# A change to a kernel

A Trainium2 kernel in Tile for eight cores. Each change is traced through the code before it is run; then its result is given, and at the end why.

## The inputs

From the reference program:

~~~python
kernel_name = 'mk_flamingo_gated_d1_seqx_r4_b375f2'
~~~

The reference program's inputs, by name, type and shape, before any split over the cores:

~~~text
x: bfloat16 [4, 512, 512]
ctx_1024: bfloat16 [4, 512, 256]
g_xattn: bfloat16 [1]
g_ffn: bfloat16 [1]
L0_xattn_in_proj_w: bfloat16 [512, 256]
L0_xattn_conv_w: bfloat16 [512, 4]
L0_xattn_conv_b: bfloat16 [512]
L0_xattn_x_proj_w: bfloat16 [48, 512]
L0_xattn_dt_proj_w: bfloat16 [512, 16]
L0_xattn_dt_proj_b: bfloat16 [512]
L0_xattn_A_log: bfloat16 [512, 16]
L0_xattn_D: bfloat16 [512]
L0_ffn_W1: bfloat16 [7, 512, 512]
L0_ffn_Wg: bfloat16 [7, 512, 512]
L0_ffn_W2: bfloat16 [7, 512, 512]
L0_ffn_Ws1: bfloat16 [512, 512]
L0_ffn_Wsg: bfloat16 [512, 512]
L0_ffn_Ws2: bfloat16 [512, 512]
L0_ffn_gate_w: bfloat16 [512, 7]
L0_ffn_gate_b: bfloat16 [7]
L0_ffn_biases: bfloat16 [7]
~~~

## The kernel

This version passes the check below.

~~~python
import concourse.bass as bass
from concourse import mybir
from concourse.masks import make_identity
from concourse.kernels.custom_comms.mesh import tile_mesh_alltoall_device, tile_mesh_allgather_device
BF = mybir.dt.bfloat16
F32 = mybir.dt.float32
U32 = mybir.dt.uint32
I32 = mybir.dt.int32
ACT = mybir.ActivationFunctionType
ALU = mybir.AluOpType
AX = mybir.AxisListType
GROUPS = [list(range(8))]
B, L, DX, DM, NS, DR = 4, 512, 512, 256, 16, 16
NE = 7
CHUNKS = [(0, 256), (256, 256)]
NR = 4
def input_shard_spec():
    return {
        "ctx_1024": (("core_b", "hbm"), None, None),
        "L0_xattn_dt_proj_w": ("core_a", None),
        "L0_xattn_dt_proj_b": ("core_a",),
        "L0_xattn_A_log": ("core_a", None),
        "L0_xattn_D": ("core_a",),
    }
def kernel(tc, ins, outs):
    nc = tc.nc
    out = outs[0]
    V, S, G, T = nc.vector, nc.scalar, nc.gpsimd, nc.tensor
    from contextlib import ExitStack
    with ExitStack() as es:
        const = es.enter_context(tc.sbuf_pool(name="const", bufs=1))
        work = es.enter_context(tc.sbuf_pool(name="work", bufs=2))
        dram = es.enter_context(tc.tile_pool(name="dram", bufs=1, space=bass.MemoryType.DRAM))
        psm = es.enter_context(tc.psum_pool(name="psm", bufs=1))
        ssm_sb = tc.sbuf_pool(name="ssm_sb", bufs=1)
        sp = ssm_sb.__enter__()
        S.preload_act_table_set("exp_and_others")
        order = tc.manual_schedule()
        order.__enter__()
        ctx_sb = sp.tile([128, 4, DM], BF, name="ctx_sb", tag="cdl", bufs=1)
        w_sb = sp.tile([128, 2, 2, DM], BF, name="w_sb", tag="wsz", bufs=1)
        nc.sync.dma_start(out=w_sb[:], in_=ins["L0_xattn_in_proj_w"][:, :].rearrange("(h p t) d -> p h t d", h=2, t=2))
        S.dma_start(out=ctx_sb[:], in_=ins["ctx_1024"][0].rearrange("(t p) d -> p t d", p=128))
        cw_bf = sp.tile([128, 2, 2, 4], BF, name="cw_bf")
        nc.sync.dma_start(out=cw_bf[:], in_=ins["L0_xattn_conv_w"][:, :].rearrange("(h p t) k -> p h t k", h=2, t=2))
        xp_sb = sp.tile([48, 512], BF, name="xp_sb")
        S.dma_start(out=xp_sb[:], in_=ins["L0_xattn_x_proj_w"][:, :])
        cb_row = sp.tile([128, 512], BF, name="cb_row")
        G.memset(cb_row[:], 0.0)
        nc.sync.dma_start(out=cb_row[0:1, :], in_=ins["L0_xattn_conv_b"][:].unsqueeze(0))
        dtw_sb = sp.tile([128, 2, DR], BF, name="dtw_sb")
        S.dma_start(out=dtw_sb[:], in_=ins["L0_xattn_dt_proj_w"][:, :].rearrange("(p t) r -> p t r", t=2))
        dtwT = sp.tile([DR + 1, 128, 2], BF, name="dtwT")
        nc.sync.dma_start(out=dtwT[DR:DR + 1, :, :].rearrange("o p t -> o (p t)"), in_=ins["L0_xattn_dt_proj_b"][:].unsqueeze(0))
        alog = sp.tile([128, 2, NS], BF, name="alog")
        S.dma_start(out=alog[:], in_=ins["L0_xattn_A_log"][:, :].rearrange("(p t) r -> p t r", t=2))
        bias_bc = const.tile([128, 8], BF, name="bias_bc")
        V.memset(bias_bc[:], -1e30)
        ident = const.tile([128, 128], BF, name="ident")
        make_identity(nc, ident[:])
        pidx_i = const.tile([128, 1], I32, name="pidx_i")
        G.iota(pidx_i[:], pattern=[[0, 1]], base=0, channel_multiplier=1)
        pid = nc.sync.partition_id()
        half_v = nc.vector.partition_id() // 4
        G.dma_start(out=bias_bc[:, 0:NE], in_=ins["L0_ffn_biases"][:].unsqueeze(0).broadcast_to([128, NE]))
        g_bf = const.tile([128, 2], BF, name="g_bf")
        G.dma_start(out=g_bf[:, 0:1], in_=ins["g_xattn"][:].unsqueeze(0).broadcast_to([128, 1]))
        G.dma_start(out=g_bf[:, 1:2], in_=ins["g_ffn"][:].unsqueeze(0).broadcast_to([128, 1]))
        D_bf = sp.tile([128, 2], BF, name="D_bf")
        G.dma_start(out=D_bf[:], in_=ins["L0_xattn_D"][:].rearrange("(p t) -> p t", t=2))
        gb_col = const.tile([NE, 1], BF, name="gb_col")
        G.dma_start(out=gb_col[:], in_=ins["L0_ffn_gate_b"][:].unsqueeze(1))
        gw_sb = sp.tile([128, 4, NE], BF, name="gw_sb")
        G.dma_start(out=gw_sb[:], in_=ins["L0_ffn_gate_w"][:, :].rearrange("(k p) e -> p k e", p=128))
        xflat = ins["x"][:, :, :].rearrange("b l d -> (b l) d")
        z_sb = sp.tile([128, 2, 512], BF, name="z_sb")
        nc.sync.dma_start(out=z_sb[:], in_=xflat[bass.ds((pid % 4) * 512 + (pid // 4) * 256, 256), :].rearrange("(p t) d -> p t d", t=2))
        xt_sb = []
        for c, (l0, Lc) in enumerate(CHUNKS):
            n = Lc // 8
            xt = const.tile([4 * n, 512], BF, name=f"xt{c}")
            for b in range(4):
                nc.sync.dma_start(out=xt[b * n:(b + 1) * n, :], in_=ins["x"][b, bass.ds(l0 + pid * n, n), :])
            xt_sb.append(xt)
        w1s, wgs, w2s = [None] * 8, [None] * 8, [None] * 8
        def load_slot(s, srcs, pool=None, **kw):
            for lst, nm, src in zip((w1s, wgs, w2s), ("w1", "wg", "w2"), srcs):
                t = (pool or const).tile([128, 4, 512], BF, name=f"{nm}_{s}")
                nc.sync.dma_start(out=t[:], in_=src, **kw)
                lst[s] = t
        def load_routed(s, pool=None, **kw):
            e = nc.sync.value_load(bidx[0:1, s:s + 1], min_val=0, max_val=NE - 1)
            load_slot(s, [ins[k][bass.ds(e, 1), :, :].rearrange("o (k p) h -> p (o k) h", p=128) for k in ("L0_ffn_W1", "L0_ffn_Wg", "L0_ffn_W2")], pool, **kw)
        def load_all_weights():
            load_slot(7, [ins[k][:, :].rearrange("(k p) h -> p k h", p=128) for k in ("L0_ffn_Ws1", "L0_ffn_Wsg", "L0_ffn_Ws2")])
            for s in range(NR):
                load_routed(s)
        ssm_ps = tc.psum_pool(name="ssm_ps", bufs=1)
        sps = ssm_ps.__enter__()
        def misc(shape, name, dt=F32, bufs=2):
            return psm.tile(shape, dt, name=name, tag="misc", bufs=bufs)
        mhalf = const.tile([128, 1], F32, name="mhalf")
        V.memset(mhalf[:], -0.5)
        halves = sp.tile([128, 256], BF, name="halves")
        G.memset(halves[:], 0.5)
        xpad = sp.tile([128, 4, 3 + 512], BF, name="xpad")
        V.memset(xpad[:, :, 0:3], 0.0)
        pidx = const.tile([128, 1], F32, name="pidx")
        V.tensor_copy(pidx[:], pidx_i[:])
        I4 = sp.tile([128, 128, 4], BF, name="I4")
        V.tensor_copy(I4[:], ident[:].unsqueeze(2).broadcast_to([128, 128, 4]))
        I16 = sp.tile([128, 128, NS], BF, name="I16")
        G.tensor_copy(I16[:], ident[:].unsqueeze(2).broadcast_to([128, 128, NS]))
        dtlo = []
        for c, (l0, Lc) in enumerate(CHUNKS):
            dl = sp.tile([DR + 1, Lc], BF, name=f"dtlo{c}")
            G.memset(dl[:], 1.0)
            dtlo.append(dl)
        dA_bufs = []
        for i in range(5):
            d = sp.tile([128, 4, 256], F32, name=f"dA{i}")
            G.memset(d[:, :, 0:1], 0.0)
            dA_bufs.append(d)
        diagD = sp.tile([128, 2, 128], BF, name="diagD")
        Dv = sp.tile([128, 2], F32, name="Dv")
        G.tensor_copy(Dv[:], D_bf[:])
        for t in range(2):
            G.tensor_scalar(diagD[:, t, :], ident[:], Dv[:, t:t + 1], None, op0=ALU.mult)
        warm = sp.tile([128, 128], BF, name="warm")
        V.memset(warm[:], 0.0)
        wps = misc([128, 128], "wps")
        for i in range(20):
            T.matmul(wps[:], warm[:], warm[:], start=True, stop=True)
        V.tensor_scalar(cw_bf[:], cw_bf[:], 0.5, None, op0=ALU.mult)
        diagcw = sp.tile([128, 4, 128, 4], BF, name="diagcw", tag="diag", bufs=1)
        def mk_diag(e):
            V.tensor_tensor(diagcw[:, e], I4[:], cw_bf[:, e // 2, e % 2, :].unsqueeze(1).broadcast_to([128, 128, 4]), op=ALU.mult)
        mk_diag(0)
        WT = sp.tile([128, 2, 4, 128], BF, name="WT")
        ctxT = sp.tile([128, 2, 512], BF, name="ctxT")
        for dk in range(2):
            pt = sps.tile([128, 4, 128], BF, name="ptw", tag="dbu", bufs=2)
            for e in range(4):
                T.transpose(pt[:, e, :], w_sb[:, e // 2, e % 2, dk * 128:(dk + 1) * 128], ident[:])
            (S.copy if dk else V.tensor_copy)(WT[:, dk], pt[:])
        for hl_ in range(2):
            pt = misc([128, 2, 2, 128], "pt", BF)
            for q in range(2):
                lt = hl_ * 2 + q
                for dk in range(2):
                    T.transpose(pt[:, dk, q, :], ctx_sb[:, lt, dk * 128:(dk + 1) * 128], ident[:])
            (S.copy if hl_ else V.tensor_copy)(ctxT[:, :, hl_ * 256:hl_ * 256 + 256], pt[:].rearrange("p a b c -> p a (b c)"))
        u = [sp.tile([128, 4, Lc], BF, name=f"u{c}") for c, (l0, Lc) in enumerate(CHUNKS)]
        xips = {}
        def in_proj_mm(c, ep, **kw):
            l0, Lc = CHUNKS[c]
            xp2 = sps.tile([128, 2, Lc], F32, name="xip", **(kw or dict(tag="dbu", bufs=2)))
            for q in range(2):
                for dk in range(2):
                    T.matmul(xp2[:, q, :], WT[:, dk, ep * 2 + q, :], ctxT[:, dk, l0:l0 + Lc], start=(dk == 0), stop=(dk == 1))
            xips[c, ep] = xp2
        def in_proj_ev(c, ep, cp):
            l0, Lc = CHUNKS[c]
            cp(xpad[:, ep * 2:ep * 2 + 2, 3 + l0:3 + l0 + Lc], xips[c, ep][:])
        zst, zrs = [], []
        def z_stats(t):
            st = work.tile([128, 6], F32, name="st")
            V.bn_stats(st[:], z_sb[:, t, :])
            zst.append(st)
        def z_rstd():
            mvs, ves = [], []
            for t in range(2):
                mvs.append(work.tile([128, 2], F32, name="mv"))
                ves.append(work.tile([128, 1], F32, name="zve"))
            for t in range(2):
                V.bn_aggr(mvs[t][:], zst[t][:])
            V.max(bsort[:], bias_bc[:])
            for t in range(2):
                V.tensor_scalar(ves[t][:], mvs[t][:, 1:2], 1e-5, None, op0=ALU.add)
            for t in range(2):
                rs = work.tile([128, 1], F32, name="rs")
                G.tensor_tensor(rs[:], ves[t][:], mhalf[:], op=ALU.pow)
                zrs.append((mvs[t], rs))
            V.max_index(bidx[:], bsort[:], bias_bc[:])
            V.tensor_scalar(thr[:], bsort[:, 2:3], -1.001, None, op0=ALU.add)
            V.tensor_copy(bidx_f[:], bidx[:])
            V.tensor_scalar(cand[:], bsort[:], thr[:], 0.0, op0=ALU.is_ge, op1=ALU.add, accum_out=nact_f[:])
            V.tensor_scalar(sel8[:], bidx_f[0:8, :], pidx[0:8, :], None, op0=ALU.is_equal)
            V.tensor_copy(nact_i[:], nact_f[:])
        xcs = {}
        def conv_mm(c, ep):
            l0, Lc = CHUNKS[c]
            xc = misc([128, 2, Lc], "xc")
            for q in range(2):
                e = ep * 2 + q
                for k in range(4):
                    T.matmul(xc[:, q, :], diagcw[:, e, :, k], xpad[:, e, l0 + k:l0 + k + Lc], start=(k == 0), stop=False)
                T.matmul(xc[:, q, :], cb_row[:, bass.ds((e // 2) * 256 + e % 2, 128, step=2)], halves[:, 0:Lc], start=False, stop=True)
            xcs[c, ep] = xc
        def conv_th(c, ep):
            xc = xcs[c, ep]
            th = work.tile([128, 2, CHUNKS[c][1]], BF, name="th")
            S.activation(th[:], xc[:], ACT.Tanh)
            xcs[c, ep] = xc, th
        def conv_u(c, ep):
            xc, th = xcs[c, ep]
            V.scalar_tensor_tensor(u[c][:, ep * 2:ep * 2 + 2, :], th[:], 1.0, xc[:], op0=ALU.add, op1=ALU.mult)
        for ep in range(2):
            in_proj_mm(0, ep)
            in_proj_ev(0, ep, S.copy if ep else V.tensor_copy)
        xpT = sp.tile([128, 4, 48], BF, name="xpT")
        xq = sps.tile([128, 4, 48], BF, name="xq", tag="y", bufs=1)
        for e in range(4):
            T.transpose(xq[:, e, :], xp_sb[:, bass.ds((e // 2) * 256 + e % 2, 128, step=2)], ident[0:48, 0:48])
        mk_diag(1)
        conv_mm(0, 0)
        An = sp.tile([128, 2, NS], F32, name="An")
        S.activation(An[:], alog[:], ACT.Exp)
        tg = const.tile([128, 2], F32, name="tg")
        S.activation(tg[:], g_bf[:], ACT.Tanh)
        conv_th(0, 0)
        mk_diag(2)
        mk_diag(3)
        conv_mm(0, 1)
        conv_th(0, 1)
        S.preload_act_table_set("natural_log_exp_and_others")
        V.tensor_copy(xpT[:], xq[:])
        dq = sps.tile([DR, 2, 128], BF, name="dq", tag="y", bufs=1)
        for t in range(2):
            T.transpose(dq[:, t, :], dtw_sb[:, t, :], ident[:])
        in_proj_mm(1, 0)
        in_proj_ev(1, 0, S.copy)
        z_stats(0)
        conv_u(0, 0)
        V.tensor_copy(dtwT[0:DR, :, :].rearrange("r p t -> r t p"), dq[:])
        in_proj_mm(1, 1, tag="y", bufs=1)
        z_stats(1)
        conv_u(0, 1)
        bsort = const.tile([128, 8], BF, name="bsort")
        bidx = const.tile([128, 8], U32, name="bidx")
        thr = const.tile([128, 1], F32, name="thr")
        cand = const.tile([128, 8], F32, name="cand")
        nact_f = const.tile([128, 1], F32, name="nact_f")
        nact_i = const.tile([128, 1], I32, name="nact_i")
        bidx_f = const.tile([128, 8], F32, name="bidx_f")
        sel8 = const.tile([8, 8], BF, name="sel8")
        uo, cbc, BT = [], [], []
        a0 = {}
        xds, bts = {}, {}
        def xproj_mm(c):
            l0, Lc = CHUNKS[c]
            xd = misc([48, Lc], "xd")
            for e in range(4):
                T.matmul(xd[:], xpT[:, e, :], u[c][:, e, :], start=(e == 0), stop=(e == 3))
            nq = Lc // 128
            bt = misc([128, nq, NS], "bt")
            for q in range(nq):
                for e in range(4):
                    T.matmul(bt[:, q, :], u[c][:, e, q * 128:(q + 1) * 128], xpT[:, e, 16:32], start=(e == 0), stop=(e == 3))
            xds[c], bts[c] = xd, bt
        def xproj_dtlo(c):
            (S.copy if c else V.tensor_copy)(dtlo[c][0:DR, :], xds[c][0:DR, :])
        crows = []
        def load_c(c, i):
            Lc = CHUNKS[c][1]
            cb_t = sp.tile([128, NS // 2, Lc], BF, name=f"cbc{c}_{i}", tag=f"cbc{(2 * c + i) % 3}", bufs=1)
            nc.sync.dma_start(out=cb_t[:], in_=crows[c][i * 8:(i + 1) * 8, :].unsqueeze(0).broadcast_to([128, NS // 2, Lc]))
            cbc[c].append(cb_t)
        def xproj_bc(c):
            l0, Lc = CHUNKS[c]
            nq = Lc // 128
            bt_sb = sp.tile([128, nq, NS], BF, name=f"BT{c}")
            S.copy(bt_sb[:], bts[c][:])
            BT.append(bt_sb)
            crow = sp.tile([48, Lc], BF, name=f"crow{c}")
            S.copy(crow[32:48, :], xds[c][32:48, :])
            crow_d = dram.tile([NS, Lc], BF, name=f"crow_d{c}")
            nc.sync.dma_start(out=crow_d[:], in_=crow[32:48, :])
            crows.append(crow_d)
            cbc.append([])
            for i in range(2 if c == 0 else 1):
                load_c(c, i)
        def own_u(c):
            o = sp.tile([128, 2, CHUNKS[c][1]], BF, name=f"uo{c}")
            V.tensor_copy(o[:], u[c][:, bass.ds(half_v * 2, 2), :])
            uo.append(o)
        delta, du, duT, dps, xms = [], [], [], [], []
        def dt_mm(c):
            l0, Lc = CHUNKS[c]
            dp = misc([128, 2, Lc], "dp")
            dps.append(dp)
            for t in range(2):
                T.matmul(dp[:, t, :], dtwT[:, :, t], dtlo[c][:], start=True, stop=True)
        def dt_clamp(c):
            l0, Lc = CHUNKS[c]
            xm = sp.tile([128, 2, Lc], F32, name=f"delta{c}", **(dict(tag="cdl", bufs=1) if c else {}))
            xms.append(xm)
            delta.append(xm)
            du.append(sp.tile([128, 2, Lc], BF, name=f"du{c}"))
            duT.append(sp.tile([128, Lc // 128, 2, 128], BF, name=f"duT{c}"))
        def soft_act(c):
            for t in range(2):
                S.activation(xms[c][:, t, :], dps[c][:, t, :], ACT.Abs)
                S.activation(xms[c][:, t, :], xms[c][:, t, :], ACT.Exp, scale=-1.0)
                S.activation(xms[c][:, t, :], xms[c][:, t, :], ACT.Ln, bias=1.0)
        def soft_max(c, t):
            V.scalar_tensor_tensor(delta[c][:, t, :], dps[c][:, t, :], 0.0, xms[c][:, t, :], op0=ALU.max, op1=ALU.add)
        def mk_du(c, t, eng):
            eng.tensor_tensor(du[c][:, t, :], delta[c][:, t, :], uo[c][:, t, :], op=ALU.mult)
        tps_ = {}
        def duT_mm(c, t):
            nq = CHUNKS[c][1] // 128
            tp = misc([128, nq, 128], "tp", BF)
            for q in range(nq):
                T.transpose(tp[:, q, :], du[c][:, t, q * 128:(q + 1) * 128], ident[:])
            tps_[c, t] = tp
        def duT_ev(c, t, cp):
            cp(duT[c][:, :, t, :], tps_[c, t][:])
        def mk_a0(c):
            for t in range(2):
                a = sp.tile([128, NS], BF, name=f"a0_{c}_{t}")
                S.activation(a[:], An[:, t, :], ACT.Exp, scale=delta[c][:, t, 0:1])
                a0[c, t] = a
        db = []
        def alloc_db(c):
            db.append([sp.tile([128, 128, NS], BF, name=f"db{c}_{q}", **(dict(tag="diag", bufs=1) if (c, q) == (1, 0) else {})) for q in range(CHUNKS[c][1] // 128)])
        alloc_db(0)
        def mk_db(c, q, n0, n1, eng):
            eng.tensor_tensor(db[c][q][:, :, n0:n1], I16[:, :, n0:n1], BT[c][:, q, n0:n1].unsqueeze(1).broadcast_to([128, 128, n1 - n0]), op=ALU.mult)
        xproj_mm(0)
        V.tensor_scalar(An[:], An[:], -1.0, None, op0=ALU.mult)
        tgh = const.tile([128, 2], F32, name="tgh")
        V.tensor_scalar(tgh[:], tg[:], 0.5, None, op0=ALU.mult)
        xproj_dtlo(0)
        dt_mm(0)
        xproj_bc(0)
        own_u(0)
        dt_clamp(0)
        z_rstd()
        for g in range(4):
            mk_db(0, 1, 4 * g, 4 * g + 4, G)
        mk_db(0, 0, 0, 4, V)
        soft_act(0)
        soft_max(0, 0)
        mk_du(0, 0, V)
        duT_mm(0, 0)
        soft_max(0, 1)
        duT_ev(0, 0, V.tensor_copy)
        mk_du(0, 1, V)
        sz = sp.tile([128, 2, 512], BF, name="sz", tag="wsz", bufs=1)
        zns, zts = [], []
        znb = []
        def sz_nb(t):
            mv, rs = zrs[t]
            nb = work.tile([128, 1], F32, name="nb")
            V.scalar_tensor_tensor(nb[:], mv[:, 0:1], -1.0, rs[:], op0=ALU.mult, op1=ALU.mult)
            znb.append(nb)
        def sz_norm(t):
            mv, rs = zrs[t]
            nb = znb[t]
            zn = work.tile([128, 512], BF, name="zn")
            S.activation(zn[:], z_sb[:, t, :], ACT.Identity, scale=rs[:], bias=nb[:])
            zns.append(zn)
        def sz_th(t):
            zt = work.tile([128, 512], BF, name="zt")
            S.activation(zt[:], zns[t][:], ACT.Tanh, scale=0.5)
            zts.append(zt)
        def sz_mul(t):
            V.scalar_tensor_tensor(sz[:, t, :], zts[t][:], 1.0, zns[t][:], op0=ALU.add, op1=ALU.mult)
        gwp = const.tile([128, 4, NE], BF, name="gwp")
        def make_gate():
            gq = misc([NE, 4, 128], "gq", BF)
            for kt in range(4):
                T.transpose(gq[:, kt, :], gw_sb[:, kt, :], ident[:])
            gT = sp.tile([NE, 4, 128], BF, name="gT")
            S.copy(gT[:], gq[:])
            gp = misc([128, 4, NE], "gp")
            for kt in range(4):
                T.matmul(gp[:, kt, :], gT[:, kt, :], sel8[0:NE, 0:NE], start=True, stop=True)
            S.copy(gwp[:], gp[:])
        a0h = {}
        GN = 4
        NG = NS // GN
        groups = [(c, t, g) for c in range(len(CHUNKS)) for t in range(2) for g in range(NG)]
        dAs, pbs, hs, hcs, ys, sends, recvs = {}, {}, {}, {}, {}, {}, {}
        def mk_dA(i):
            c, t, g = groups[i]
            Lc = CHUNKS[c][1]
            dA = dA_bufs[i % 5]
            for j in range(GN):
                S.activation(dA[:, j, 1:Lc], delta[c][:, t, 1:Lc], ACT.Exp, scale=An[:, t, g * GN + j:g * GN + j + 1])
            dAs[i] = dA
        def mk_dBu(i):
            c, t, g = groups[i]
            Lc = CHUNKS[c][1]
            nq, per_bank = Lc // 128, 512 // Lc
            pb = sps.tile([128, GN, Lc], F32, name="pb", tag="dbu", bufs=2)
            for j in range(GN // per_bank):
                n0 = g * GN + j * per_bank
                js = slice(j * per_bank, (j + 1) * per_bank)
                for q in range(nq):
                    T.matmul(pb[:, js, q * 128:(q + 1) * 128], duT[c][:, q, t, :], db[c][q][:, :, n0:n0 + per_bank].rearrange("p l n -> p n l"),
                             start=(q == 0), stop=(q == nq - 1 and not c), skip_group_check=True)
                if c:
                    T.matmul(pb[:, js, 0:1], ident[:], a0h[c, t][:, n0:n0 + per_bank].unsqueeze(2), start=False, stop=True, skip_group_check=True)
            pbs[i] = pb
        def scan(i):
            c, t, g = groups[i]
            h = sp.tile([128, GN, CHUNKS[c][1]], BF, name="h", bufs=4)
            V.tensor_tensor_scan(h[:].rearrange("p a b -> p (a b)"), dAs[i][:].rearrange("p a b -> p (a b)"),
                                 pbs[i][:].rearrange("p a b -> p (a b)"), 0.0, op0=ALU.mult, op1=ALU.add)
            hs[i] = h
        def mk_hc(i):
            c, t, g = groups[i]
            gs = slice(g * GN, (g + 1) * GN)
            hc = sp.tile([128, GN, CHUNKS[c][1]], BF, name="hc", bufs=3)
            (V if t == 1 and g == NG - 1 else G).tensor_tensor(hc[:], hs[i][:], cbc[c][g * GN // 8][:, (g * GN) % 8:(g * GN) % 8 + GN, :], op=ALU.mult)
            hcs[i] = hc
        hls = {}
        def keep_last(i):
            c, t, g = groups[i]
            if g == 0:
                hls[c, t] = sp.tile([128, NS], BF, name=f"hl{c}_{t}")
            G.tensor_copy(hls[c, t][:, g * GN:(g + 1) * GN], hs[i][:, :, CHUNKS[c][1] - 1])
        def carry(c, t):
            a0h[c + 1, t] = const.tile([128, NS], BF, name=f"a0h{c}_{t}")
            G.tensor_tensor(a0h[c + 1, t][:], a0[c + 1, t][:], hls[c, t][:], op=ALU.mult)
        def mk_y(i):
            c, t, g = groups[i]
            Lc = CHUNKS[c][1]
            if g == 0:
                ys[c, t] = sps.tile([128, Lc], F32, name="y", tag="y", bufs=1)
                T.matmul(ys[c, t][:], diagD[:, t, :], uo[c][:, t, :], start=True, stop=False)
            for j in range(GN):
                T.matmul(ys[c, t][:], ident[:], hcs[i][:, j, :], start=False, stop=(g == NG - 1 and j == GN - 1))
        def mk_send(c, t):
            l0, Lc = CHUNKS[c]
            if t == 0:
                sends[c] = const.tile([128, 8, 2, Lc // 8], BF, name=f"send{c}")
            V.scalar_tensor_tensor(sends[c][:, :, t, :], ys[c, t][:].rearrange("p (s l) -> p s l", s=8), tgh[:, 0:1],
                                   sz[:, t, l0:l0 + Lc].rearrange("p (s l) -> p s l", s=8), op0=ALU.mult, op1=ALU.mult)
        def a2a(c):
            recvs[c] = const.tile([128, 8, 2, CHUNKS[c][1] // 8], BF, name=f"recv{c}")
            tile_mesh_alltoall_device(tc, recvs[c][:].rearrange("p a b c -> p a (b c)"), sends[c][:].rearrange("p a b c -> p a (b c)"),
                                      "R p S f -> S p R f", replica_groups=GROUPS)
        x1s, xnT, wbc, outp = {}, {}, {}, {}
        def route_steps(c):
            l0, Lc = CHUNKS[c]
            n = Lc // 8
            tk = 4 * n
            st_ = {}
            def rv():
                rv = work.tile([128, 2, 2, 4, n], BF, name="rv")
                for h in range(2):
                    S.copy(rv[:, h], recvs[c][:, h * 4:(h + 1) * 4].rearrange("p b t l -> p t b l"))
                st_["rv"] = rv
            def r0():
                rv = st_["rv"]
                xp_ = misc([tk, 512], "x1p")
                T.matmul(xp_[:], ident[0:tk, 0:tk], xt_sb[c][:], start=True, stop=False, skip_group_check=True)
                for kt in range(4):
                    T.matmul(xp_[:, bass.ds((kt // 2) * 256 + kt % 2, 128, step=2)], rv[:, kt // 2, kt % 2].rearrange("p b l -> p (b l)"), ident[:], start=False, stop=(kt == 3), skip_group_check=True)
                x1 = const.tile([tk, 512], F32, name=f"x1{c}")
                S.copy(x1[:], xp_[:])
                x1s[c] = x1
                st_["xp"] = xp_
            def bn(src):
                st = work.tile([tk, 6], F32, name="st2")
                V.bn_stats(st[:], src[:])
                mv = work.tile([tk, 2], F32, name="mv2")
                V.bn_aggr(mv[:], st[:])
                ve = work.tile([tk, 1], F32, name="ve")
                V.tensor_scalar(ve[:], mv[:, 1:2], 1e-5, None, op0=ALU.add)
                nm = work.tile([tk, 1], F32, name="nm")
                V.tensor_scalar(nm[:], mv[:, 0:1], -1.0, None, op0=ALU.mult)
                r = work.tile([tk, 1], F32, name="r")
                G.tensor_tensor(r[:], ve[:], mhalf[0:tk, 0:1], op=ALU.pow)
                st_["mv"], st_["r"], st_["nm"] = mv, r, nm
            def r1():
                bn(x1s[c])
                nb = work.tile([tk, 1], F32, name="nb2")
                G.tensor_tensor(nb[:], st_["nm"][:], st_["r"][:], op=ALU.mult)
                st_["nb"] = nb
            def r1p():
                bn(st_["xp"])
            def xr_act():
                xr = work.tile([tk, 512], BF, name="xr")
                S.activation(xr[:], x1s[c][:], ACT.Identity, scale=st_["r"][:], bias=st_["nb"][:])
                st_["xr"] = xr
            def xr_dve():
                xr = work.tile([tk, 512], BF, name="xr")
                V.tensor_scalar(xr[:], x1s[c][:], st_["mv"][:, 0:1], st_["r"][:], op0=ALU.subtract, op1=ALU.mult)
                st_["xr"] = xr
            def tr():
                xnp = misc([128, 4, tk], "xnp", BF)
                for kt in range(4):
                    T.transpose(xnp[:, kt, :], st_["xr"][:, kt * 128:(kt + 1) * 128], ident[0:tk, 0:tk])
                xn = const.tile([128, 4, tk], BF, name=f"xnT{c}")
                S.copy(xn[:], xnp[:])
                xnT[c] = xn
                lg = misc([tk, NE], "lg")
                for kt in range(4):
                    T.matmul(lg[:], xn[:, kt, :], gwp[:, kt, :], start=(kt == 0), stop=False)
                T.matmul(lg[:], gb_col[:].broadcast_to([NE, tk]), sel8[0:NE, 0:NE], start=False, stop=True)
                st_["lg"] = lg
                xw = const.tile([128, 4, tk], BF, name=f"xw{c}7", bufs=1)
                S.activation(xw[:], xnp[:], ACT.Copy, scale=tgh[:, 1:2])
                xws[c, 7] = xw
            def mx():
                mx = work.tile([tk, 1], F32, name="mx")
                V.tensor_reduce(mx[:], st_["lg"][:], axis=AX.X, op=ALU.max, negate=True)
                pe = work.tile([tk, 8], F32, name="pe")
                G.memset(pe[:], 0.0)
                st_["mx"], st_["pe"] = mx, pe
            def ex():
                ps_ = work.tile([tk, 1], F32, name="psx")
                S.activation(st_["pe"][:, 0:NE], st_["lg"][:], ACT.Exp, bias=st_["mx"][:], accum_out=ps_[:])
                st_["ps"] = ps_
            def r6():
                pe = st_["pe"]
                rp = work.tile([tk, 1], F32, name="rp")
                V.reciprocal(rp[:], st_["ps"][:])
                bi = work.tile([tk, 8], F32, name="bi")
                V.scalar_tensor_tensor(bi[:], pe[:], rp[:], bsort[0:tk, :], op0=ALU.mult, op1=ALU.add)
                b8 = work.tile([tk, 8], F32, name="b8")
                V.max(b8[:], bi[:])
                wm = work.tile([tk, 8], F32, name="wm")
                ws = work.tile([tk, 1], F32, name="ws")
                V.scalar_tensor_tensor(wm[:], bi[:], b8[:, 2:3], pe[:], op0=ALU.is_ge, op1=ALU.mult, accum_out=ws[:])
                V.reciprocal(ws[:], ws[:])
                wf = work.tile([tk, 8], BF, name="wf")
                V.tensor_scalar(wf[:], wm[:], ws[:], tgh[0:tk, 1:2], op0=ALU.mult, op1=ALU.mult)
                st_["wf"] = wf
            def wb():
                wf = st_["wf"]
                wb = const.tile([128, 8, tk], BF, name=f"wbc{c}")
                for q in (0, 1):
                    wbp = misc([128, 4, tk], "wbp")
                    for j in range(4 - q):
                        s = q * 4 + j
                        T.matmul(wbp[:, j, :], wf[:, s:s + 1].broadcast_to([tk, 128]), ident[0:tk, 0:tk], start=True, stop=True)
                    S.copy(wb[:, q * 4:q * 4 + 4 - q, :], wbp[:, 0:4 - q, :])
                wbc[c] = wb
                if c == 0:
                    outp[c] = psm.tile([tk, 512], F32, name=f"outp{c}", tag=f"outp{c}", bufs=1)
                else:
                    outp[c] = sps.tile([tk, 512], F32, name=f"outp{c}", tag="y", bufs=1)
            return dict(rv=rv, r0=r0, r1=r1, r1p=r1p, xr_act=xr_act, xr_dve=xr_dve, tr=tr, mx=mx, ex=ex, r6=r6, wb=wb)
        xws, hpss, ths, hids = {}, {}, {}, {}
        def ex_xw(c, s, eng):
            tk = CHUNKS[c][1] // 2
            xw = const.tile([128, 4, tk], BF, name="xw", tag="xw", bufs=3)
            eng.tensor_tensor(xw[:], xnT[c][:], wbc[c][:, s, :].unsqueeze(1).broadcast_to([128, 4, tk]), op=ALU.mult)
            xws[c, s] = xw
        def ex_mm(c, s, i=None):
            tk = CHUNKS[c][1] // 2
            if not i:
                if (c, s) in ((0, 7), (0, 0), (0, 1), (0, 2), (1, 7)):
                    hpss[c, s] = [misc([128, 4, tk], f"hps_{q}")[:] for q in range(2)]
                else:
                    hp = sps.tile([128, 2, 4, tk], F32, name="hps", tag="dbu", bufs=2)
                    hpss[c, s] = [hp[:, q] for q in range(2)]
            hps = hpss[c, s]
            for i_ in ((0, 1) if i is None else (i,)):
                w, xx = ((w1s, xnT[c]), (wgs, xws.get((c, s))))[i_]
                for ht in range(4):
                    for kt in range(4):
                        T.matmul(hps[i_][:, ht, :], w[s][:, kt, ht * 128:(ht + 1) * 128], xx[:, kt, :], start=(kt == 0), stop=(kt == 3))
        def ex_act(c, s):
            tk = CHUNKS[c][1] // 2
            th = const.tile([128, 4, tk], BF, name="eth", **(dict(tag="eth17", bufs=1) if (c, s) == (1, 7) else dict(tag="eth", bufs=2)))
            S.activation(th[:], hpss[c, s][0], ACT.Tanh, scale=0.5)
            ths[c, s] = th
        def ex_dve(c, s):
            tk = CHUNKS[c][1] // 2
            sl = const.tile([128, 4, tk], BF, name="esl", tag="esl", bufs=2)
            V.scalar_tensor_tensor(sl[:], ths[c, s][:], 1.0, hpss[c, s][0], op0=ALU.add, op1=ALU.mult)
            hid = const.tile([128, 4, tk], BF, name="hid", tag="hid", bufs=3)
            V.tensor_tensor(hid[:], sl[:], hpss[c, s][1], op=ALU.mult)
            hids[c, s] = hid
        def ex_w2(c, s, first):
            for ht in range(4):
                T.matmul(outp[c][:], hids[c, s][:, ht, :], w2s[s][:, ht, :], start=(first and ht == 0), stop=False, skip_group_check=True)
        def finish(c, tail):
            l0, Lc = CHUNKS[c]
            n = Lc // 8
            tk = 4 * n
            for q in range(2):
                qs = slice(q * 256, (q + 1) * 256)
                ob = tail.tile([tk, 256], BF, name=f"ob{c}_{q}")
                V.tensor_tensor(ob[:], outp[c][:, qs], x1s[c][:, qs], op=ALU.add)
                ev = tail.tile([tk, 8, 256], BF, name=f"every{c}_{q}")
                tile_mesh_allgather_device(tc, ev[:], ob[:], "R p f -> S p R f", replica_groups=GROUPS)
                for b in range(4):
                    eng = nc.sync if b % 2 else nc.scalar
                    eng.dma_start(out=out[b, l0:l0 + Lc, qs].rearrange("(r j) d -> j r d", r=8), in_=ev[b * n:(b + 1) * n])
        R0, R1 = route_steps(0), route_steps(1)
        L0 = [7] + list(range(NR))
        ln_set, exp_set = "natural_log_exp_and_others", "exp_and_others"
        early = {
            -1: [lambda: duT_mm(0, 1), lambda: duT_ev(0, 1, S.copy)],
            0: [lambda: in_proj_ev(1, 1, S.copy), lambda: conv_mm(1, 0), lambda: S.preload_act_table_set(exp_set), lambda: conv_th(1, 0)],
            1: [lambda: conv_mm(1, 1), lambda: conv_th(1, 1), lambda: sz_norm(0), lambda: sz_norm(1)],
            2: [lambda: sz_th(0), lambda: sz_th(1), lambda: S.preload_act_table_set(ln_set)],
            3: [lambda: xproj_mm(1), lambda: xproj_dtlo(1), lambda: xproj_bc(1), lambda: dt_mm(1), lambda: dt_clamp(1), lambda: soft_act(1)],
            4: [lambda: S.preload_act_table_set(exp_set)],
            5: [lambda: mk_a0(1)],
            6: [lambda: duT_mm(1, 0), lambda: duT_mm(1, 1), lambda: duT_ev(1, 0, S.copy), lambda: duT_ev(1, 1, S.copy)],
            8: [make_gate],
            11: [R0["xr_act"], R0["tr"]],
            12: [R0["ex"], lambda: ex_mm(0, 7), lambda: ex_act(0, 7)],
            13: [R0["wb"], lambda: ex_xw(0, 0, V), lambda: ex_xw(0, 1, G), lambda: ex_mm(0, 0), lambda: ex_act(0, 0)],
            14: [lambda: ex_w2(0, 7, True), lambda: ex_mm(0, 1), lambda: ex_act(0, 1), lambda: ex_xw(0, 2, G)],
            15: [lambda: ex_mm(0, 2), lambda: ex_act(0, 2), lambda: ex_xw(0, 3, G)],
        }
        after_dA = {9: [R0["rv"], R0["r0"]]}
        late = {
            -1: [lambda: mk_db(0, 0, 4, 8, V)],
            0: [lambda: mk_db(0, 0, 8, 16, V), lambda: sz_nb(0), lambda: sz_nb(1), load_all_weights],
            1: [lambda: conv_u(1, 0)],
            2: [lambda: conv_u(1, 1), lambda: sz_mul(0)],
            3: [lambda: own_u(1), lambda: sz_mul(1)],
            4: [lambda: soft_max(1, 0), lambda: soft_max(1, 1), lambda: mk_du(1, 0, G), lambda: mk_du(1, 1, G), lambda: alloc_db(1), lambda: mk_db(1, 1, 0, 8, V)],
            5: [lambda: mk_db(1, 0, 0, 8, V)],
            6: [lambda: mk_db(1, 0, 8, 16, V), lambda: load_c(1, 1), lambda: carry(0, 0)],
            7: [lambda: mk_db(1, 1, 8, 16, V)],
            8: [lambda: carry(0, 1)],
            10: [R0["r1"]],
            11: [R0["mx"]],
            12: [R0["r6"], lambda: ex_dve(0, 7)],
            13: [lambda: ex_dve(0, 0)],
            14: [lambda: ex_dve(0, 1)],
        }
        LA, LB = 3, 1
        n_g = len(groups)
        nA = 0
        def y_send(k):
            mk_y(k)
        def send(k):
            c, t, g = groups[k]
            if g == NG - 1:
                mk_send(c, t)
                if t == 1:
                    a2a(c)
        ny = 0
        for i in range(-LA, n_g):
            if i + LB >= 0 and i + LB < n_g:
                mk_dBu(i + LB)
            if i >= 0:
                scan(i)
            done = []
            while ny < n_g and (ny <= i - 2 or (ny == i - 1 and ny in hcs and groups[ny][1:] == (1, NG - 1))):
                mk_y(ny)
                done.append(ny)
                ny += 1
            for f in early.get(i, ()):
                f()
            while nA < n_g and nA <= i + LA and groups[nA][0] < len(delta) and (groups[nA][0] == 0 or i >= 5):
                mk_dA(nA)
                nA += 1
            for f in after_dA.get(i, ()):
                f()
            if i >= 0:
                mk_hc(i)
                if groups[i][0] + 1 < len(CHUNKS):
                    keep_last(i)
            for k in done:
                send(k)
            for f in late.get(i, ()):
                f()
        for k in (n_g - 2, n_g - 1):
            mk_y(k)
            send(k)
        ex_dve(0, 2)
        ex_mm(0, 3)
        ex_act(0, 3)
        ex_w2(0, 0, False)
        ex_w2(0, 1, False)
        ex_dve(0, 3)
        R1["rv"]()
        R1["r0"]()
        ex_w2(0, 2, False)
        R1["r1p"]()
        ex_w2(0, 3, False)
        R1["xr_dve"]()
        R1["tr"]()
        R1["mx"]()
        R1["ex"]()
        ex_mm(1, 7, 0)
        ex_act(1, 7)
        R1["r6"]()
        R1["wb"]()
        order.__exit__(None, None, None)
        nact = nc.values_load(nact_i[0:1, 0:1], min_val=3, max_val=7)
        ssm_sb.__exit__(None, None, None)
        def optional(c, s):
            if s >= NE:
                return
            with tc.If(nact > s):
                ex_xw(c, s, V)
                ex_mm(c, s)
                ex_act(c, s)
                ex_dve(c, s)
                ex_w2(c, s, False)
                optional(c, s + 1)
        with tc.sbuf_pool(name="tail_sb", bufs=1) as tail:
            nact_s = nc.sync.value_load(nact_i[0:1, 0:1], min_val=3, max_val=7)
            for s in range(NR, NE):
                load_routed(s, tail, cond=nact_s > s, bounds_check="skip_entire_dma")
            optional(0, NR)
            finish(0, tail)
            with tc.manual_schedule():
                ex_xw(1, 0, V)
                ex_mm(1, 7, 1)
                for j, s in enumerate(L0):
                    if j:
                        ex_mm(1, s)
                        ex_act(1, s)
                        ex_w2(1, L0[j - 1], j == 1)
                    ex_dve(1, s)
                    if j + 2 < len(L0):
                        ex_xw(1, L0[j + 2], G)
                ex_w2(1, L0[-1], False)
            optional(1, NR)
            finish(1, tail)
        ssm_ps.__exit__(None, None, None)
~~~

## The check

Each version is built for the chip and then run in the instruction-level simulator with its race detector on. The run must end, and the outputs must be finite and agree with the reference within bounds. A version can fail by a data race, a semaphore race, a deadlock, NaN or inf, wrong values, a read of memory that it has not written, or a refusal by the build. The simulator fills memory that was never written with NaN and refuses most reads of bytes that still belong to an earlier tile. Tile gives a tile its slot at its first write; tiles of one tag take their slots in the order in which the code first writes them, while other ready work may be reordered; a deadlock over slots is found when the kernel is built. The race detector takes semaphore waits and drains, with what follows from them, as order. Queue order serves between TensorE's matmuls and transposes, except in the row-tile case below; on another engine it does not order a compute instruction's write after an earlier compute instruction's read, whatever the distance. It also counts as data races, when nothing orders them, two engines on one PSUM bank and 32-partition quadrant, reads included; two matmuls from different row tiles of one tiling mode into one bank and quadrant; and two Pool instructions in which different Q7 cores both read or both write the same 16 partitions, the cores being counted from each operand's start partition. A wait on an engine's compute instruction covers its earlier compute instructions. Most reads of SBUF or PSUM bytes last written under another tensor's name are refused, padding included.

## Change 1, to the kernel above

~~~diff
--- before.py
+++ after.py
@@ -429,16 +429,16 @@
             c, t, g = groups[i]
             Lc = CHUNKS[c][1]
             if g == 0:
-                ys[c, t] = sps.tile([128, Lc], F32, name="y", tag="y", bufs=1)
-                T.matmul(ys[c, t][:], diagD[:, t, :], uo[c][:, t, :], start=True, stop=False)
+                if t == 0:
+                    ys[c] = sps.tile([128, 2, Lc], F32, name="y", tag="y", bufs=1)
+                T.matmul(ys[c][:, t, :], diagD[:, t, :], uo[c][:, t, :], start=True, stop=False, skip_group_check=True)
             for j in range(GN):
-                T.matmul(ys[c, t][:], ident[:], hcs[i][:, j, :], start=False, stop=(g == NG - 1 and j == GN - 1))
-        def mk_send(c, t):
-            l0, Lc = CHUNKS[c]
-            if t == 0:
-                sends[c] = const.tile([128, 8, 2, Lc // 8], BF, name=f"send{c}")
-            V.scalar_tensor_tensor(sends[c][:, :, t, :], ys[c, t][:].rearrange("p (s l) -> p s l", s=8), tgh[:, 0:1],
-                                   sz[:, t, l0:l0 + Lc].rearrange("p (s l) -> p s l", s=8), op0=ALU.mult, op1=ALU.mult)
+                T.matmul(ys[c][:, t, :], ident[:], hcs[i][:, j, :], start=False, stop=(g == NG - 1 and j == GN - 1), skip_group_check=True)
+        def mk_send(c):
+            l0, Lc = CHUNKS[c]
+            sends[c] = const.tile([128, 8, 2, Lc // 8], BF, name=f"send{c}")
+            V.scalar_tensor_tensor(sends[c][:].rearrange("p s t l -> p t s l"), ys[c][:].rearrange("p t (s l) -> p t s l", s=8), tgh[:, 0:1],
+                                   sz[:, :, l0:l0 + Lc].rearrange("p t (s l) -> p t s l", s=8), op0=ALU.mult, op1=ALU.mult)
         def a2a(c):
             recvs[c] = const.tile([128, 8, 2, CHUNKS[c][1] // 8], BF, name=f"recv{c}")
             tile_mesh_alltoall_device(tc, recvs[c][:].rearrange("p a b c -> p a (b c)"), sends[c][:].rearrange("p a b c -> p a (b c)"),
@@ -460,10 +460,13 @@
                 T.matmul(xp_[:], ident[0:tk, 0:tk], xt_sb[c][:], start=True, stop=False, skip_group_check=True)
                 for kt in range(4):
                     T.matmul(xp_[:, bass.ds((kt // 2) * 256 + kt % 2, 128, step=2)], rv[:, kt // 2, kt % 2].rearrange("p b l -> p (b l)"), ident[:], start=False, stop=(kt == 3), skip_group_check=True)
+                st_["xp"] = xp_
+                if c == 0:
+                    x1_ev()
+            def x1_ev():
                 x1 = const.tile([tk, 512], F32, name=f"x1{c}")
-                S.copy(x1[:], xp_[:])
+                S.copy(x1[:], st_["xp"][:])
                 x1s[c] = x1
-                st_["xp"] = xp_
             def bn(src):
                 st = work.tile([tk, 6], F32, name="st2")
                 V.bn_stats(st[:], src[:])
@@ -491,13 +494,15 @@
                 xr = work.tile([tk, 512], BF, name="xr")
                 V.tensor_scalar(xr[:], x1s[c][:], st_["mv"][:, 0:1], st_["r"][:], op0=ALU.subtract, op1=ALU.mult)
                 st_["xr"] = xr
-            def tr():
+            def tr(filler=None):
                 xnp = misc([128, 4, tk], "xnp", BF)
                 for kt in range(4):
                     T.transpose(xnp[:, kt, :], st_["xr"][:, kt * 128:(kt + 1) * 128], ident[0:tk, 0:tk])
                 xn = const.tile([128, 4, tk], BF, name=f"xnT{c}")
                 S.copy(xn[:], xnp[:])
                 xnT[c] = xn
+                if filler:
+                    filler()
                 lg = misc([tk, NE], "lg")
                 for kt in range(4):
                     T.matmul(lg[:], xn[:, kt, :], gwp[:, kt, :], start=(kt == 0), stop=False)
@@ -534,18 +539,16 @@
             def wb():
                 wf = st_["wf"]
                 wb = const.tile([128, 8, tk], BF, name=f"wbc{c}")
+                if c:
+                    wd = sps.tile([128, 2, 4, tk], F32, name="wbp", tag="dbu", bufs=2)
                 for q in (0, 1):
-                    wbp = misc([128, 4, tk], "wbp")
+                    wbp = wd[:, q] if c else misc([128, 4, tk], "wbp")[:]
                     for j in range(4 - q):
                         s = q * 4 + j
                         T.matmul(wbp[:, j, :], wf[:, s:s + 1].broadcast_to([tk, 128]), ident[0:tk, 0:tk], start=True, stop=True)
                     S.copy(wb[:, q * 4:q * 4 + 4 - q, :], wbp[:, 0:4 - q, :])
                 wbc[c] = wb
-                if c == 0:
-                    outp[c] = psm.tile([tk, 512], F32, name=f"outp{c}", tag=f"outp{c}", bufs=1)
-                else:
-                    outp[c] = sps.tile([tk, 512], F32, name=f"outp{c}", tag="y", bufs=1)
-            return dict(rv=rv, r0=r0, r1=r1, r1p=r1p, xr_act=xr_act, xr_dve=xr_dve, tr=tr, mx=mx, ex=ex, r6=r6, wb=wb)
+            return dict(x1_ev=x1_ev, rv=rv, r0=r0, r1=r1, r1p=r1p, xr_act=xr_act, xr_dve=xr_dve, tr=tr, mx=mx, ex=ex, r6=r6, wb=wb)
         xws, hpss, ths, hids = {}, {}, {}, {}
         def ex_xw(c, s, eng):
             tk = CHUNKS[c][1] // 2
@@ -579,6 +582,12 @@
             V.tensor_tensor(hid[:], sl[:], hpss[c, s][1], op=ALU.mult)
             hids[c, s] = hid
         def ex_w2(c, s, first):
+            if first:
+                tk = CHUNKS[c][1] // 2
+                if c == 0:
+                    outp[c] = psm.tile([tk, 512], F32, name=f"outp{c}", tag=f"outp{c}", bufs=1)
+                else:
+                    outp[c] = sps.tile([tk, 512], F32, name=f"outp{c}", tag="y", bufs=1)
             for ht in range(4):
                 T.matmul(outp[c][:], hids[c, s][:, ht, :], w2s[s][:, ht, :], start=(first and ht == 0), stop=False, skip_group_check=True)
         def finish(c, tail):
@@ -600,34 +609,33 @@
         early = {
             -1: [lambda: duT_mm(0, 1), lambda: duT_ev(0, 1, S.copy)],
             0: [lambda: in_proj_ev(1, 1, S.copy), lambda: conv_mm(1, 0), lambda: S.preload_act_table_set(exp_set), lambda: conv_th(1, 0)],
-            1: [lambda: conv_mm(1, 1), lambda: conv_th(1, 1), lambda: sz_norm(0), lambda: sz_norm(1)],
-            2: [lambda: sz_th(0), lambda: sz_th(1), lambda: S.preload_act_table_set(ln_set)],
+            1: [lambda: conv_mm(1, 1), lambda: conv_th(1, 1), lambda: S.preload_act_table_set(ln_set)],
             3: [lambda: xproj_mm(1), lambda: xproj_dtlo(1), lambda: xproj_bc(1), lambda: dt_mm(1), lambda: dt_clamp(1), lambda: soft_act(1)],
-            4: [lambda: S.preload_act_table_set(exp_set)],
-            5: [lambda: mk_a0(1)],
-            6: [lambda: duT_mm(1, 0), lambda: duT_mm(1, 1), lambda: duT_ev(1, 0, S.copy), lambda: duT_ev(1, 1, S.copy)],
+            4: [lambda: S.preload_act_table_set(exp_set), lambda: sz_norm(0)],
+            5: [lambda: mk_a0(1), lambda: sz_norm(1)],
+            6: [lambda: duT_mm(1, 0), lambda: duT_mm(1, 1), lambda: duT_ev(1, 0, S.copy), lambda: duT_ev(1, 1, S.copy), lambda: sz_th(0)],
+            7: [lambda: sz_th(1)],
             8: [make_gate],
+            10: [R0["rv"], R0["r0"]],
             11: [R0["xr_act"], R0["tr"]],
-            12: [R0["ex"], lambda: ex_mm(0, 7), lambda: ex_act(0, 7)],
-            13: [R0["wb"], lambda: ex_xw(0, 0, V), lambda: ex_xw(0, 1, G), lambda: ex_mm(0, 0), lambda: ex_act(0, 0)],
-            14: [lambda: ex_w2(0, 7, True), lambda: ex_mm(0, 1), lambda: ex_act(0, 1), lambda: ex_xw(0, 2, G)],
+            12: [lambda: ex_mm(0, 7), lambda: ex_act(0, 7)],
+            13: [R0["wb"], lambda: ex_xw(0, 0, V), lambda: ex_xw(0, 1, G), lambda: ex_mm(0, 0, 0), lambda: ex_act(0, 0), lambda: ex_w2(0, 7, True), lambda: ex_mm(0, 0, 1)],
+            14: [lambda: ex_mm(0, 1), lambda: ex_act(0, 1), lambda: ex_xw(0, 2, G)],
             15: [lambda: ex_mm(0, 2), lambda: ex_act(0, 2), lambda: ex_xw(0, 3, G)],
         }
-        after_dA = {9: [R0["rv"], R0["r0"]]}
+        pre_hc = {10: [R0["r1"]]}
         late = {
             -1: [lambda: mk_db(0, 0, 4, 8, V)],
             0: [lambda: mk_db(0, 0, 8, 16, V), lambda: sz_nb(0), lambda: sz_nb(1), load_all_weights],
             1: [lambda: conv_u(1, 0)],
-            2: [lambda: conv_u(1, 1), lambda: sz_mul(0)],
-            3: [lambda: own_u(1), lambda: sz_mul(1)],
+            2: [lambda: conv_u(1, 1)],
+            3: [lambda: own_u(1)],
             4: [lambda: soft_max(1, 0), lambda: soft_max(1, 1), lambda: mk_du(1, 0, G), lambda: mk_du(1, 1, G), lambda: alloc_db(1), lambda: mk_db(1, 1, 0, 8, V)],
             5: [lambda: mk_db(1, 0, 0, 8, V)],
-            6: [lambda: mk_db(1, 0, 8, 16, V), lambda: load_c(1, 1), lambda: carry(0, 0)],
-            7: [lambda: mk_db(1, 1, 8, 16, V)],
+            6: [lambda: mk_db(1, 0, 8, 16, V), lambda: load_c(1, 1), lambda: carry(0, 0), lambda: sz_mul(0)],
+            7: [lambda: mk_db(1, 1, 8, 16, V), lambda: sz_mul(1)],
             8: [lambda: carry(0, 1)],
-            10: [R0["r1"]],
-            11: [R0["mx"]],
-            12: [R0["r6"], lambda: ex_dve(0, 7)],
+            12: [R0["mx"], R0["ex"], R0["r6"], lambda: ex_dve(0, 7)],
             13: [lambda: ex_dve(0, 0)],
             14: [lambda: ex_dve(0, 1)],
         }
@@ -638,10 +646,9 @@
             mk_y(k)
         def send(k):
             c, t, g = groups[k]
-            if g == NG - 1:
-                mk_send(c, t)
-                if t == 1:
-                    a2a(c)
+            if g == NG - 1 and t == 1:
+                mk_send(c)
+                a2a(c)
         ny = 0
         for i in range(-LA, n_g):
             if i + LB >= 0 and i + LB < n_g:
@@ -658,7 +665,7 @@
             while nA < n_g and nA <= i + LA and groups[nA][0] < len(delta) and (groups[nA][0] == 0 or i >= 5):
                 mk_dA(nA)
                 nA += 1
-            for f in after_dA.get(i, ()):
+            for f in pre_hc.get(i, ()):
                 f()
             if i >= 0:
                 mk_hc(i)
@@ -675,21 +682,21 @@
         ex_mm(0, 3)
         ex_act(0, 3)
         ex_w2(0, 0, False)
-        ex_w2(0, 1, False)
         ex_dve(0, 3)
         R1["rv"]()
         R1["r0"]()
+        R1["r1p"]()
+        R1["x1_ev"]()
+        ex_w2(0, 1, False)
         ex_w2(0, 2, False)
-        R1["r1p"]()
-        ex_w2(0, 3, False)
         R1["xr_dve"]()
-        R1["tr"]()
+        R1["tr"](lambda: ex_w2(0, 3, False))
         R1["mx"]()
         R1["ex"]()
         ex_mm(1, 7, 0)
         ex_act(1, 7)
         R1["r6"]()
-        R1["wb"]()
+        ex_mm(1, 7, 1)
         order.__exit__(None, None, None)
         nact = nc.values_load(nact_i[0:1, 0:1], min_val=3, max_val=7)
         ssm_sb.__exit__(None, None, None)
@@ -710,16 +717,18 @@
             optional(0, NR)
             finish(0, tail)
             with tc.manual_schedule():
+                R1["wb"]()
+                ex_dve(1, 7)
                 ex_xw(1, 0, V)
-                ex_mm(1, 7, 1)
+                ex_xw(1, 1, V)
                 for j, s in enumerate(L0):
                     if j:
                         ex_mm(1, s)
                         ex_act(1, s)
                         ex_w2(1, L0[j - 1], j == 1)
-                    ex_dve(1, s)
-                    if j + 2 < len(L0):
-                        ex_xw(1, L0[j + 2], G)
+                        ex_dve(1, s)
+                    if 0 < j and j + 2 < len(L0):
+                        ex_xw(1, L0[j + 2], V)
                 ex_w2(1, L0[-1], False)
             optional(1, NR)
             finish(1, tail)
~~~

### Trace

1. Hunks in order.
- `mk_y`/`mk_send`: one `ys[c]` tile `[128, 2, 256]` F32 (tag "y", bufs=1) replaces two; a single send op covers both t.
- `r0`: the x1 copy is split off as `x1_ev`.
- `tr(filler)`: optional work before `lg`.
- `wb`: for c=1 it writes a "dbu" tile; the `outp` allocation leaves.
- `ex_w2`: allocates `outp[c]` on `first`.
- Tables: `sz_*`, `R0` steps, `ex_mm(0, 0)` and `ex_w2(0, 7)` move; `pre_hc` replaces `after_dA`.
- `send`: only at t=1.
- End: `x1_ev`, `ex_w2` and `ex_mm(1, 7, 1)` are reordered.
- Tail: `R1["wb"]`, `ex_dve(1, 7)` and `ex_xw(1, 1, V)` precede the loop, and xw work goes to V.

2. Does the merged y fit, and does t=1's `start=True` damage t=0? 2·256·4 = 2048 bytes, exactly one bank; tag "y" already held the `xip` tile of that size. `ny` rises by one, so t=0 (groups 0 to 3) is fully accumulated before group 4 issues its start for t=1. The Trainium skill's PSUM page says `first_mm` clears bits over the whole bank and leaves data. No t=0 matmul follows, so its sum survives. For c=1 the starts are at `mk_y(8)` and `mk_y(12)`, in the same order. `in_proj_mm` has the same shape: half 0 complete, then half 1 starts, then both are read.

3. When is y read and its slot reused? At i=8 `mk_y(6)` runs, and `mk_y(7)` by the `ny == i - 1` clause; then `send(7)` runs `mk_send(0)`. `ys[1]` is first written by `mk_y(8)` at i=10, after that read in program order. After the loop `mk_y(14)`, `mk_y(15)` and `mk_send(1)` come, and `outp[1]` takes the slot at `ex_w2(1, 7, True)`, j=1. No writer of "y" needs a later reader.

4. Are the new send operands right? Out is `sends` as (t, s, l), steps 32, 64, 1, counts 2, 8, 32. In0 is y, steps 256, 32, 1; in1 is sz, steps 512, 32, 1. All are [128, 2, 8, 32], three free dims, which the vector page's three 3-D patterns hold. One tensor is in PSUM, the output is BF in SBUF, and every start is partition 0. Element (s, t, l) gets y[t, 32s+l], as before.

5. Is sz ready for it? `sz_nb` is late at 0; `sz_norm(0)` and `sz_norm(1)` early at 4 and 5; `sz_th` early at 6 and 7; `sz_mul` late at 6 and 7. The send is at the end of i=8, so both halves exist. Tags rs, nb, mv, zn and zt hold two tiles each with bufs=2, and no later tile takes those names. Tanh runs under `exp_set`, loaded at early 4; `soft_act(1)` at 3 keeps `ln_set` from early 1, after `conv_th(1, 1)`.

6. The R0 steps and "misc" (two slots, say A and B). gq takes A, gp B, x1p A, xnp B, lg A. `r0` calls `x1_ev` for c=0, so `x1s[0]` exists before `r1` in `pre_hc` at 10; xr_act is at 11. Now early 12 runs `ex_mm(0, 7)`: hps_0 takes B, free after the `xw` activation on xnp. hps_1 needs A, but lg is still to be read by `mx` and `ex`, which are now late at 12. Is that a slot deadlock?

7. T stalls at hps_1's first matmul. V's path to `mx` is scan(12), whose pb(12) was made by `mk_dBu` at i=11; V needs nothing behind the stall. S's path to `ex` is `ex_act(0, 7)`, reading hps_0, whose matmuls are ahead of the stall, and then `mk_dA(15)`, which waits for scan(10). G's memset of pe follows `mk_hc(12)`, which needs scan(12) and the hc slot freed by `mk_y(9)` at i=11. So mx and ex finish, lg releases, hps_1 runs, and only then does `ex_dve(0, 7)`, after r6 on V, read it. There is no cycle between the queues.

8. Would the builder insist on one total order under `manual_schedule`? The unchanged code has the same form: `xproj_mm(0)` fills both misc slots with xd and bt, `dt_mm(0)` then first-writes dp, and only afterwards `xproj_bc(0)` reads `bts[0]` and `xds[0][32:48]`. That kernel passes, so a writer stalled ahead of another engine's later-listed reader is accepted.

9. Early 13: wbp twice takes the slots that `ex_dve(0, 7)` releases at late 12. `ex_mm(0, 0, 0)`: `if not i` holds for 0, so both hps tiles are made and q=0 is written; `ex_w2(0, 7, True)` creates `outp[0]`; `ex_mm(0, 0, 1)` does not reallocate and reads `xws[0, 0]`, made just before. (0,1) at 14 follows `ex_dve(0, 0)`, late 13. PSUM is misc 2 + outp0 1 + dbu 4 + y 1 = 8 banks, unchanged.

10. After the loop. hid's three slots: 7 has 0, (0,0) 1, (0,1) 2, (0,2) 0, (0,3) 1. `ex_dve(0, 3)` needs `ex_w2(0, 0)`, still ahead of it; `ex_w2(0, 1)` moving later blocks nothing. `r1p` (V) and `x1_ev` (S) both read xp in one bank; a collision? Tile serializes same-bank pairs of two engines within a tensor. `xr_dve` follows `x1_ev`. The filler writes outp[0]'s bank, disjoint from xnp and lg. hps_0 of (1,7) takes xnp's slot and hps_1 takes lg's, after mx and ex.

11. Tail. (1,7) holds both misc slots across the Ifs; `optional` uses "dbu" for s ≥ 4, and c=1's wb uses "dbu" too, so no slot is wanted from misc. `wf` is in `work`, `ident` and `wbc` in `const`; nothing is read from the closed `ssm_sb`. wd is 4 KiB with q one bank each; the q=1 copy reads three of four columns, all written. xw's three slots: (1,0), (1,1), j=1 makes s=2, j=2 makes s=3 over (1,0), read at j=1. All four exist before use. `ex_dve(1, 7)` precedes `ex_w2(1, 7)` at j=1, and j≥1 does its own `ex_dve`.

12. Weighing: every moved read keeps its producer ahead, and the sums are unchanged apart from order. The riskiest access is hps_1 of `ex_mm(0, 7)` taking lg's slot before `mx` and `ex` are listed; `late` 12, with mx and ex ahead of `ex_dve(0, 7)`, closes it. The forecast is a pass, with a slot deadlock as the remaining doubt.

Verdict before the run: it passes the check (chance of passing: 83 in 100).

### Result

The version was refused by the build.

~~~text
AssertionError: scalar_tensor_tensor: out lowers to [[512, 128], [32, 2], [64, 8], [1, 32]], which has 3 free dimensions of more than one element; the compiler back end takes at most two besides the partition dimension (contiguous dimensions merge: slice or rearrange the operand so that they do, or issue one scalar_tensor_tensor per outer index) (the compiler back end: "ScalarTensorTensor instruction requires 2D or 3D inputs")
~~~

## Trying a fix

The build refuses `scalar_tensor_tensor` because its out has three free dimensions and the back end takes two. The [512, 128] is the partition dimension. In `mk_send`, `sends[c]` is [128, 8, 2, 32], so `"p s t l -> p t s l"` gives t step 32, s step 64, l step 1: the message's [32, 2], [64, 8], [1, 32]. Two s rows lie 64 apart around the other t half, so nothing merges; in the order s, t, l the out would merge but y's steps 32, 256, 1 would not. Step 4 wrongly accepted three. A repair that keeps `scalar_tensor_tensor` needs at most two free dimensions, after merging, on every operand. Issuing one instruction per t gives out [64, 8], [1, 32] and leaves the exchange's layout, the shared y tile and the joint send point alone. No other changed operand shows this slip.

~~~diff
--- before.py
+++ after.py
@@ -438,6 +438,7 @@
             l0, Lc = CHUNKS[c]
             sends[c] = const.tile([128, 8, 2, Lc // 8], BF, name=f"send{c}")
-            V.scalar_tensor_tensor(sends[c][:].rearrange("p s t l -> p t s l"), ys[c][:].rearrange("p t (s l) -> p t s l", s=8), tgh[:, 0:1],
-                                   sz[:, :, l0:l0 + Lc].rearrange("p t (s l) -> p t s l", s=8), op0=ALU.mult, op1=ALU.mult)
+            for t in range(2):
+                V.scalar_tensor_tensor(sends[c][:, :, t, :], ys[c][:, t, :].rearrange("p (s l) -> p s l", s=8), tgh[:, 0:1],
+                                       sz[:, t, l0:l0 + Lc].rearrange("p (s l) -> p s l", s=8), op0=ALU.mult, op1=ALU.mult)
         def a2a(c):
             recvs[c] = const.tile([128, 8, 2, CHUNKS[c][1] // 8], BF, name=f"recv{c}")
~~~

Each instruction now has out [64, 8], [1, 32], while y and sz each cover 256 contiguous elements, so two free dimensions suffice. The two writes are disjoint and together fill `sends[c]` before `a2a`; y's single slot is released after the second read. No tile or byte is added. The remaining risk is a fault the refusal hid, chiefly the slot wait of `ex_mm(0, 7)` on lg, which has a precedent in `dt_mm(0)`. Chance of passing: 86 in 100.

The patched version passed the check.

The run confirms that two instructions with two free dimensions each satisfy the build and that nothing hidden behind the refusal fails the check, the slot wait on lg included; the patched version was not run on a chip. The patch cures the fault. It gives up the single send instruction, while the shared y tile and joint send point stay. Looping over t in `send` is another place to mend.

## Why change 1 failed

The deciding rule comes from the message: `scalar_tensor_tensor` takes at most two free dimensions of more than one element, counted after merging. Neighbouring dimensions merge only where the outer step equals the inner step times the inner count. The whole y tile merges to one run and the sz view to two dimensions; out alone does not. Before the change, `sends[c][:, :, t, :]` fixed t in every send, which kept out at two.

On a chip. The build refuses this version, so no program exists and nothing reaches a chip.

The trace in hindsight. Step 4 went wrong. It wrote the out pattern correctly and then closed it with "three free dims, which the vector page's three 3-D patterns hold". That assumed that 3-D leaves three dimensions after the partition, whereas the message counts the partition among them.

Step 4 also called all three operands [128, 2, 8, 32] without merging. The old line's one instruction per t, and the other `scalar_tensor_tensor` calls, none needing more than two free dimensions after merging, were the printed hints. They suggest the limit but do not state it.

The forecast kept a slot deadlock as its remaining doubt. The patched version keeps the slots and banks that the trace examined, and it passed, so steps 6 to 8 hold.

To carry over. When a change gives a `scalar_tensor_tensor` a new operand view, as when it fuses two instructions into one, merge each operand's step and count pairs and count what is left: the build takes at most two free dimensions of more than one element besides the partition.
